# A change to a kernel

A Trainium2 kernel in raw Bass. Each change is traced through the code before it is run; then its result is given, and at the end why.

## The inputs

From the reference program:

~~~python
kernel_name = 'mk_gnn_preln_d1_gnn_r8_4055bd'
_drawn_inputs = setup_inputs
def setup_inputs(seed: int=0):
    np.random.seed(seed)
    _w = jnp.asarray
    def _rec_inputs():
        import jax
        import jax.numpy as jnp
        _gk = jax.random.key(seed)
        x = -0.000202 + 1 * jax.random.normal(jax.random.fold_in(_gk, 1), (6250, 64), jnp.float32)
        src = jax.random.randint(jax.random.fold_in(_gk, 2), (200000,), 0, 6250, jnp.int32)
        dst = jax.random.randint(jax.random.fold_in(_gk, 3), (200000,), 0, 6250, jnp.int32)
        _o = jnp.argsort(dst, stable=True)
        src = src[_o]
        dst = dst[_o]
        edge_attr_64 = jax.random.uniform(jax.random.fold_in(_gk, 12), (200000, 64), jnp.float32, 0.0, 1)
        return (x, src, dst, edge_attr_64)
    x, src, dst, edge_attr_64 = _rec_inputs()
    def _L0_gnn_setup():
        import jax, jax.numpy as jnp
        import numpy as np
        N, E, D, K = (12500, 156250, 64, 64)
        key = jax.random.key(seed)
        ks = jax.random.split(key, 12)
        s = 1.0 / np.sqrt(D)
        return {'x': jax.random.normal(ks[0], (N, D), dtype=jnp.float32), 'i': jax.random.randint(ks[1], (E,), 0, N), 'j': jax.random.randint(ks[2], (E,), 0, N), 'rbf': jax.random.uniform(ks[3], (E, K), dtype=jnp.float32), 'Wf1': jax.random.uniform(ks[4], (D, K), jnp.float32, -s, s), 'bf1': jax.random.uniform(ks[5], (D,), jnp.float32, -s, s), 'Wf2': jax.random.uniform(ks[6], (D, D), jnp.float32, -s, s), 'bf2': jax.random.uniform(ks[7], (D,), jnp.float32, -s, s), 'Wl': jax.random.uniform(ks[8], (D, D), jnp.float32, -s, s), 'bl': jax.random.uniform(ks[9], (D,), jnp.float32, -s, s), 'gamma': jnp.ones((D,), jnp.float32), 'beta': jnp.zeros((D,), jnp.float32)}
    _L0_gnn_all = _L0_gnn_setup()
    _L0_gnn_in = {k: v for k, v in _L0_gnn_all.items() if k in ('Wf1', 'bf1', 'Wf2', 'bf2', 'Wl', 'bl', 'gamma', 'beta')}
    del _L0_gnn_all
    return {'x': x, 'src': src, 'dst': dst, 'edge_attr_64': edge_attr_64, 'L0_gnn_Wf1': _L0_gnn_in['Wf1'], 'L0_gnn_bf1': _L0_gnn_in['bf1'], 'L0_gnn_Wf2': _L0_gnn_in['Wf2'], 'L0_gnn_bf2': _L0_gnn_in['bf2'], 'L0_gnn_Wl': _L0_gnn_in['Wl'], 'L0_gnn_bl': _L0_gnn_in['bl'], 'L0_gnn_gamma': _L0_gnn_in['gamma'], 'L0_gnn_beta': _L0_gnn_in['beta']}
def setup_inputs(seed=0):
    import zlib
    import numpy as np
    out = dict(_drawn_inputs(seed))
    spreads = {'L0_gnn_gamma': (1.0, 0.2), 'L0_gnn_beta': (0.0, 0.1)}
    factors = {}
    for name, (base, spread) in spreads.items():
        noise = np.random.default_rng([zlib.crc32(name.encode()), seed]).standard_normal(out[name].shape)
        drawn = base * np.exp(spread * noise) if base else spread * noise
        out[name] = jnp.asarray(drawn.astype(out[name].dtype))
    for name, factor in factors.items():
        out[name] = (out[name] * factor).astype(out[name].dtype)
    return out
~~~

## The kernel

This version passes the check below. Parts that the changes do not touch are left out, as marked.

~~~python
from contextlib import ExitStack
import concourse.bass as bass
from concourse import mybir
ALU = mybir.AluOpType
ACT = mybir.ActivationFunctionType
AX_X = mybir.AxisListType.X
F32 = mybir.dt.float32
I32 = mybir.dt.int32
I16 = mybir.dt.int16
BF16 = mybir.dt.bfloat16
U32 = mybir.dt.uint32
P = 128
D = 64
NODES = 6250
EDGES = 200000
TILES = 8
# ... lines 17 to 24 stand in the diff
EPS = 1e-5
BATCH = 8
C_IDENT, C_MASK, C_SPARE, C_PLACE = 0, P, 2 * P, 2 * P + 1
CONST_COLS = C_PLACE + 1
# ... lines 29 to 35 stand in the diff
            return ctx.enter_context(nc.sbuf_tensor(name, shape, dt))
        def psum(name, cols=512):
            return ctx.enter_context(nc.psum_tensor(name, [P, cols], F32))
        def sem(name):
            return ctx.enter_context(nc.semaphore(name))
        def pair(make):
            return [make(u) for u in range(2)]
        rows_dram = nc.dram_tensor("id_rows", (UNITS, 2 * TILES * P), I16, kind="Internal").ap()
        wxh_dram = nc.dram_tensor("wxh_rows", (ROWS, D), F32, kind="Internal").ap()
        sums_dram = [nc.dram_tensor(f"sums{j}", (ROWS, D), F32, kind="Internal").ap() for j in range(TILES)]
        x = sb("x", [P, W, D])
        h = sb("h", [P, W, D])
        work = sb("work", [P, W, D])
        square = sb("square", [P, W, D])
        zeros = sb("zeros", [P, W * D])
        stat = sb("stat", [P, 4, W])
# ... lines 52 to 65 stand in the diff
        dst_span = sb("dst_span", [BLOCKS, 3, 2])
        dst_far = sb("dst_far", [BLOCKS, 1])
        scattered = sb("scattered", [1, 1], I32)
        window_rows = sb("window_rows", [P, 2, BLOCKS])
        eps = sb("eps", [P, 1])
        silu_first = sb("silu_first", [P, 1])
        attr = pair(lambda u: sb(f"attr{u}", [P, HALF]))
        index = pair(lambda u: sb(f"index{u}", [P, 2 * TILES], I32))
        rows = pair(lambda u: sb(f"rows{u}", [P, 2 * TILES, P], I16))
        window = pair(lambda u: sb(f"window{u}", [P, D]))
        onehot = pair(lambda u: sb(f"onehot{u}", [P, TILES, P]))
        src = pair(lambda u: sb(f"src{u}", [P, TILES]))
        hidden = pair(lambda u: sb(f"hidden{u}", [P, HALF]))
        gathered = pair(lambda u: sb(f"gathered{u}", [P, TILES, D]))
        msg = pair(lambda u: sb(f"msg{u}", [P, TILES, D]))
# ... lines 81 to 89 stand in the diff
        ps_sum = psum("ps_sum")
        ps_gather = psum("ps_gather")
        ps_turn = pair(lambda s: psum(f"ps_turn{s}"))
        ps_first = psum("ps_first")
        ps_far = psum("ps_far")
        ident = const[:, C_IDENT:C_IDENT + P]
# ... lines 96 to 104 left out
        bl = value[:, V_BL:V_BL + D]
        x_loaded = pair(lambda u: sem(f"x_loaded{u}"))
        const_loaded = sem("const_loaded")
        zeros_ready = sem("zeros_ready")
        eps_ready = sem("eps_ready")
        ln_step = sem("ln_step")
        centred = sem("centred")
        squared = sem("squared")
        variance = sem("variance")
        deviation = sem("deviation")
        h_ready = sem("h_ready")
# ... lines 116 to 118 left out
        wxh_done = sem("wxh_done")
        wxh_ready = sem("wxh_ready")
        wxh_stored = sem("wxh_stored")
        ids_loaded = sem("ids_loaded")
# ... lines 123 to 134 left out
        rows_loaded = pair(lambda u: sem(f"rows_loaded{u}"))
        window_loaded = pair(lambda u: sem(f"window_loaded{u}"))
        onehot_built = pair(lambda u: sem(f"onehot_built{u}"))
        picked = pair(lambda u: sem(f"picked{u}"))
        picked_copied = pair(lambda u: sem(f"picked_copied{u}"))
        attr_loaded = pair(lambda u: sem(f"attr_loaded{u}"))
        index_loaded = pair(lambda u: sem(f"index_loaded{u}"))
        mlp1_done = pair(lambda u: sem(f"mlp1_done{u}"))
        silu_done = pair(lambda u: sem(f"silu_done{u}"))
        src_ready = pair(lambda u: sem(f"src_ready{u}"))
        match_built = pair(lambda u: sem(f"match_built{u}"))
        spare_done = sem("spare_done")
        target_ready = pair(lambda u: sem(f"target_ready{u}"))
        filter_done = pair(lambda u: sem(f"filter_done{u}"))
        gather_done = pair(lambda u: sem(f"gather_done{u}"))
        load_go = sem("load_go")
        window_go = sem("window_go")
        gather_go = sem("gather_go")
        scatter_go = sem("scatter_go")
# ... lines 154 to 160 stand in the diff
        y_done = sem("y_done")
        normal_done = sem("normal_done")
        out_ready = sem("out_ready")
        out_stored = sem("out_stored")
        def node_rows(t):
            return t.rearrange("(p w) d -> p w d", p=P)
        BATCHES = [slice(w0, min(w0 + BATCH, W)) for w0 in range(0, W, BATCH)]
        HALVES = [slice(0, 26), slice(26, W)]
        def size(part):
# ... lines 170 to 175 stand in the diff
            with eng.If(indirect == 0):
                edges(True)
            with eng.Else():
                edges(False)
# ... lines 180 to 240 stand in the diff
            steps = [0]
            def then_next(ins):
                steps[0] += 1
                ins.then_inc(pool_step, 1)
                pool.wait_ge(pool_step, steps[0])
            nc.gpsimd.memset(eps[:], EPS).then_inc(eps_ready, 1)
            nc.gpsimd.memset(ones16[:], 1.0).then_inc(b2_ready, 1)
            nc.gpsimd.memset(zeros[:], 0.0).then_inc(zeros_ready, 1)
            def b2_split():
                pool.wait_ge(b2_loaded, 32)
                rest = b2[:]
                then_next(nc.gpsimd.memset(b2_sum[:], 0.0))
                for n in range(THIRDS):
                    then_next(nc.gpsimd.tensor_copy(b2_part[:], rest))
                    if n < THIRDS - 1:
                        then_next(nc.gpsimd.tensor_tensor(b2_rest[:], rest, b2_part[:], ALU.subtract))
                        rest = b2_rest[:]
# ... lines 258 to 311 stand in the diff
                cols = part.stop - part.start
                pool.wait_ge(normal_done, n + 1)
                then_next(nc.gpsimd.tensor_tensor(work[:, part], work[:, part],
                                                  gamma.rearrange("p (o d) -> p o d", o=1)
                                                  .to_broadcast([P, cols, D]), ALU.mult))
                nc.gpsimd.tensor_tensor(work[:, part], work[:, part], x[:, part], ALU.add).then_inc(out_ready, 1)
# ... lines 318 to 330 stand in the diff
        def project(pe, n):
            cols = size(BATCHES[n])
            pe.wait_ge(hT_ready, n + 1)
            if n >= 2:
                pe.wait_ge(wxh_ready, n - 1)
            for k in range(cols // P):
# ... lines 337 to 348 stand in the diff
                pe.wait_ge(onehot_built[u], b + 1)
                for j in range(TILES):
                    last = nc.tensor.matmul(ps_gather[:, j * D:(j + 1) * D], onehot[u][:, j], window[u][:],
# ... lines 352 to 365 stand in the diff
            for j in range(TILES):
                last = nc.tensor.matmul(ps_sum[:, j * D:(j + 1) * D], last_match[u][:, j], msg[u][:, j],
                                        start=True, stop=True)
            last.then_inc(sum_done[u], 1)
        @block.tensor
        def _(pe):
            pe.wait_ge(const_loaded, 32)
            pe.wait_ge(first_ready, 1)
            for u in range(2):
                last = nc.tensor.transpose(ps_first[:, u * BLOCKS:(u + 1) * BLOCKS],
                                           dst_first[:, u:u + 1].to_broadcast([BLOCKS, P]),
                                           ident[0:BLOCKS, 0:BLOCKS])
            last.then_inc(first_spread, 1)
            pe.wait_ge(far_ready, 1)
            nc.tensor.transpose(ps_far[0:1, 0:BLOCKS], dst_far[:], ident[0:BLOCKS, 0:BLOCKS]).then_inc(far_turned, 1)
            for n, part in enumerate(BATCHES):
                pe.wait_ge(h_ready, n + 1)
                if n >= 2:
                    pe.wait_ge(hT_ready, n - 1)
                for k in range(size(part) // P):
                    last = nc.tensor.transpose(ps_turn[n % 2][:, k * P:(k + 1) * P],
                                               flat(h[:, part.start + 2 * k:part.start + 2 * k + 2, :]), ident)
                last.then_inc(h_turned, 1)
                if n >= 1:
                    project(pe, n - 1)
            project(pe, len(BATCHES) - 1)
            pe.wait_ge(b2_ready, 2)
            pe.wait_ge(wxh_ready, len(BATCHES))
# ... lines 394 to 421 stand in the diff
            act.dma_start(b2[:], b2_in).then_inc(b2_loaded, 16)
            act.dma_start(third[:], third_in).then_inc(b2_loaded, 16)
            act.dma_start(const[:], const_in).then_inc(const_loaded, 16)
            act.dma_start(value[:], value_in).then_inc(const_loaded, 16)
            act.wait_ge(ids_loaded, 16)
            nc.scalar.copy(ids16[:], ids[:]).then_inc(ids16_ready, 1)
            for n, half in enumerate(HALVES):
                act.wait_ge(centred, n + 1)
                nc.scalar.activation(square[:, half], work[:, half], ACT.Square).then_inc(squared, 1)
            act.wait_ge(variance, 1)
            act.wait_ge(eps_ready, 1)
            nc.scalar.activation(stat[:, 3], stat[:, 2], ACT.Sqrt, bias=eps[:], scale=1.0 / D).then_inc(deviation, 1)
            for n, part in enumerate(BATCHES):
                cols = size(part)
                act.wait_ge(h_turned, n + 1)
                if n >= 2:
# ... lines 438 to 472 stand in the diff
                act.dma_start(node_rows(out)[:, BATCHES[n]], work[:, BATCHES[n]]).then_inc(out_stored, 16)
            for n, part in enumerate(BATCHES):
                act.wait_ge(variance, n + 2)
                nc.scalar.activation(stat[:, 3, part], stat[:, 2, part], ACT.Sqrt, bias=eps[:],
                                     scale=1.0 / D).then_inc(deviation, 1)
                if n >= 2:
                    store(n - 2)
            store(len(BATCHES) - 2)
            store(len(BATCHES) - 1)
            act.wait_ge(out_stored, 16 * len(BATCHES))
        @block.vector
        def _(dve):
            steps = [0]
            def then_next(ins):
                steps[0] += 1
                ins.then_inc(ln_step, 1)
                dve.wait_ge(ln_step, steps[0])
            def wide(column, n):
                return column.rearrange("p (w o) -> p w o", o=1).to_broadcast([P, n, D])
            def centre(part, y):
                then_next(nc.vector.tensor_reduce(stat[:, 0, part], y, AX_X, ALU.add))
# ... lines 494 to 504 stand in the diff
            then_next(nc.vector.scalar_tensor_tensor(out=high, in0=high, scalar=1.0 - P, in1=first,
# ... lines 506 to 518 stand in the diff
                                    place, None, ALU.add).then_inc(window_rows_ready, 1)
            dve.wait_ge(far_turned, 1)
# ... lines 521 to 551 stand in the diff
                for j in range(TILES):
                    last = nc.vector.scalar_tensor_tensor(
                        out=last_match[u][:, j], in0=rows[u][:, j, :],
# ... lines 555 to 561 stand in the diff
                    dve.wait_ge(picked_copied[u], b + 1)
                else:
                    dve.wait_ge(gather_done[u], 16 * TILES * (b + 1))
# ... lines 565 to 605 stand in the diff
                nc.vector.tensor_reduce(stat[:, 2, part], square[:, part], AX_X, ALU.add).then_inc(variance, 1)
                dve.wait_ge(deviation, n + 2)
                then_next(nc.vector.reciprocal(stat[:, 0, part], stat[:, 3, part]))
                nc.vector.tensor_tensor(work[:, part], work[:, part], wide(stat[:, 0, part], cols), ALU.mult
                                        ).then_inc(normal_done, 1)
def kernel(**inputs):
    import numpy as np
    import concourse.bacc as bacc
    from concourse.bass_utils import run_bass_kernel_spmd
    def get(name):
        return np.asarray(inputs[name])
    f32 = np.float32
    x = np.zeros((ROWS, D), f32)
    x[:NODES] = get("x")
    attr = np.zeros((UNITS * UNIT, D), f32)
    attr[:EDGES] = get("edge_attr_64")
    attr = np.ascontiguousarray(attr.reshape(UNITS, 2, HALF, D).transpose(0, 1, 3, 2)).reshape(UNITS, P, HALF)
    def by_tile(ids, fill):
        padded = fill.astype(np.int32)
        padded[:EDGES] = ids
        return padded.reshape(UNITS, 2, CHUNKS, P).transpose(0, 3, 2, 1).reshape(UNITS, P, TILES)
    places = np.arange(UNITS * UNIT)
    index = np.ascontiguousarray(np.concatenate(
        [by_tile(get("src"), NODES + places % P), by_tile(get("dst"), np.full_like(places, NODES - 1))], axis=2))
    rows = np.ascontiguousarray(index.transpose(0, 2, 1)).reshape(BLOCKS, 2, 2 * TILES, P)
    const = np.zeros((P, CONST_COLS), f32)
    const[:, C_PLACE] = np.arange(P)
    third = np.eye(THIRDS, dtype=f32)
    const[:, C_IDENT:C_IDENT + P] = np.eye(P)
    const[:, C_MASK:C_MASK + P] = np.triu(np.ones((P, P)))
    const[:, C_SPARE] = NODES + np.arange(P)
    value = np.zeros((P, VALUE_COLS), f32)
    for at, name in ((V_W1, "L0_gnn_Wf1"), (V_W2, "L0_gnn_Wf2"), (V_WL, "L0_gnn_Wl")):
        value[:D, at:at + D] = get(name).T
        value[D:, at + D:at + P] = get(name).T
    value[:, V_GAMMA:V_GAMMA + D] = get("L0_gnn_gamma")
    value[:, V_BETA:V_BETA + D] = get("L0_gnn_beta")
# ... lines 643 to 649 stand in the diff
    args = [nc.dram_tensor(name, a.shape, mybir.dt.from_np(a.dtype), kind="ExternalInput").ap()
            for name, a in arrays.items()]
    out = nc.dram_tensor("out_rows", (ROWS, D), F32, kind="ExternalOutput").ap()
    build(nc, *args, out)
    result = run_bass_kernel_spmd(nc, [arrays], core_ids=[0])
    return result.results[0]["out_rows"][:NODES]
~~~

## The check

Each version is built for the chip and then run in the instruction-level simulator with its race detector on. The run must end, and the outputs must be finite and agree with the reference within bounds. A version can fail by a data race, a semaphore race, a deadlock, NaN or inf, wrong values, a read of memory that it has not written, or a refusal by the build. The simulator fills memory that was never written with NaN and refuses most reads of bytes that still belong to an earlier tile.

## Change 1, to the kernel above

~~~diff
--- before.py
+++ after.py
@@ -17,8 +17,11 @@
 UNIT = TILES * P
 HALF = UNIT // 2
 CHUNKS = TILES // 2
-UNITS = 2 * (-(-EDGES // (2 * UNIT)))
+QUAD = 4
+UNITS = QUAD * (-(-EDGES // (QUAD * UNIT)))
+QUADS = UNITS // QUAD
 BLOCKS = UNITS // 2
+FEW = TILES // 2
 W = -(-(NODES + P) // P)
 W += W % 2
 ROWS = W * P
@@ -29,7 +32,12 @@
 V_W1, V_W2, V_WL, V_GAMMA, V_BETA, V_BL, V_B1 = 0, P, 2 * P, 3 * P, 3 * P + D, 3 * P + 2 * D, 3 * P + 3 * D
 VALUE_COLS = V_B1 + 1
 THIRDS = 3
-B2_COLS = TILES * D
+def scatters(g):
+    held = [j for j in range(TILES) if g * UNIT + (j % 2) * HALF + (j // 2) * P < EDGES]
+    few = g < QUAD or g >= UNITS - QUAD
+    return [(j, j % FEW if few else j) for j in held]
+def landings(a, g):
+    return 16 * sum(to == a for before in range(g) for _, to in scatters(before))
 def build(nc, x_in, attr_in, index_in, rows_in, third_in, const_in, value_in, b2_in, out):
     with ExitStack() as ctx:
         def sb(name, shape, dt=F32):
@@ -52,14 +60,14 @@
         hT = pair(lambda u: sb(f"hT{u}", [P, 512]))
         const = sb("const", [P, CONST_COLS])
         value = sb("value", [P, VALUE_COLS])
-        b2 = sb("b2", [THIRDS, B2_COLS])
+        b2 = sb("b2", [THIRDS, D])
         third = sb("third", [THIRDS, THIRDS])
         ones16 = sb("ones16", [THIRDS, P], BF16)
-        b2_part = sb("b2_part", [THIRDS, TILES * D], BF16)
-        b2_rest = sb("b2_rest", [THIRDS, TILES * D])
-        b2_sum = sb("b2_sum", [THIRDS, TILES * D])
-        b2_row = sb("b2_row", [THIRDS, TILES * D])
-        b2_thirds = sb("b2_thirds", [THIRDS, TILES * D], BF16)
+        b2_part = sb("b2_part", [THIRDS, D], BF16)
+        b2_rest = sb("b2_rest", [THIRDS, D])
+        b2_sum = sb("b2_sum", [THIRDS, D])
+        b2_row = sb("b2_row", [THIRDS, D])
+        b2_thirds = sb("b2_thirds", [THIRDS, D], BF16)
         ids = sb("ids", [BLOCKS, 2, 2 * TILES, P], I32)
         ids16 = sb("ids16", [BLOCKS, 2, 2 * TILES, P], I16)
         dst_first = sb("dst_first", [BLOCKS, 2])
@@ -81,9 +89,10 @@
         last_match = pair(lambda u: sb(f"last_match{u}", [P, TILES, P]))
         matches = pair(lambda u: sb(f"matches{u}", [P, TILES]))
         spare = pair(lambda u: sb(f"spare{u}", [P, TILES]))
-        target = pair(lambda u: sb(f"target{u}", [P, TILES], U32))
-        summed = pair(lambda u: sb(f"summed{u}", [P, TILES, D]))
-        parts = pair(lambda u: sb(f"parts{u}", [P, TILES, BATCH, D]))
+        target = [sb(f"target{q}", [P, TILES], U32) for q in range(QUAD)]
+        summed = [sb(f"summed{q}", [P, TILES, D]) for q in range(QUAD)]
+        parts = pair(lambda u: sb(f"parts{u}", [P, FEW, BATCH, D]))
+        more = [square[:], zeros[:].rearrange("p (w d) -> p w d", d=D)] + [sb(f"more{k}", [P, W, D])[:] for k in range(2)]
         side = pair(lambda u: sb(f"side{u}", [P, BATCH, D]))
         ps_hidden = psum("ps_hidden")
         ps_filter = psum("ps_filter")
@@ -154,7 +163,11 @@
         msg_done = sem("msg_done")
         sum_done = pair(lambda u: sem(f"sum_done{u}"))
         sum_copied = sem("sum_copied")
-        settled = [sem(f"settled{j}") for j in range(TILES)]
+        earlier_landed = sem("earlier_landed")
+        cleared = [sem(f"cleared{a}") for a in range(TILES)]
+        settled = [sem(f"settled{a}") for a in range(TILES)]
+        more_loaded = [sem(f"more_loaded{k}") for k in range(TILES - FEW)]
+        more_added = sem("more_added")
         parts_loaded = pair(lambda u: sem(f"parts_loaded{u}"))
         whole_done = sem("whole_done")
         side_done = sem("side_done")
@@ -170,6 +183,19 @@
             return (part.stop - part.start) * D
         def flat(t):
             return t.rearrange("p w d -> p (w d)")
+        def run_units(eng, step):
+            for t in range(QUAD):
+                step(t, 0)
+            with eng.Fori(0, QUADS - 2) as r:
+                for t in range(QUAD, 2 * QUAD):
+                    step(t, r)
+            for t in range(UNITS - QUAD, UNITS):
+                step(t, 0)
+        def uses(t, r):
+            return 2 * r + t // 2
+        def clear(eng, a):
+            eng.dma_start(node_rows(sums_dram[a]), zeros[:].rearrange("p (w d) -> p w d", d=D)
+                          ).then_inc(cleared[a], 16)
         def choose(eng, edges):
             eng.wait_ge(way_ready, 1)
             indirect = eng.value_load(scattered[0:1, 0:1], min_val=0, max_val=1)
@@ -180,61 +206,77 @@
         block = ctx.enter_context(nc.Block())
         @block.sync
         def _(sp):
-            sp.dma_start(ids[:], rows_in).then_inc(ids_loaded, 16)
             for u in range(2):
                 sp.dma_start(x[:, HALVES[u]], node_rows(x_in)[:, HALVES[u]]).then_inc(x_loaded[u], 16)
-            def load(g, u):
+            sp.dma_start(ids[:], rows_in).then_inc(ids_loaded, 16)
+            def load(t, r=0):
+                u, g = t % 2, QUAD * r + t
                 sp.dma_start(index[u][:], index_in[g]).then_inc(index_loaded[u], 16)
                 sp.dma_start(attr[u][:], attr_in[g]).then_inc(attr_loaded[u], 16)
-            def load_rows(g, u):
+            def load_rows(t, r=0):
+                u, g = t % 2, QUAD * r + t
                 sp.dma_start(rows[u][:].rearrange("p j e -> p (j e)"),
                              rows_dram[bass.ds(g, 1)].to_broadcast([P, 2 * TILES * P])).then_inc(rows_loaded[u], 16)
-            def buffers_free(u, n, windowed):
+            def buffers_free(t, r, windowed):
+                u, n = t % 2, uses(t, r)
                 if not windowed:
                     sp.wait_ge(gather_done[u], 16 * TILES * n)
                 sp.wait_ge(src_ready[u], n)
                 sp.wait_ge(match_built[u], n)
                 sp.wait_ge(mlp1_done[u], n)
                 sp.sem_inc(load_go, 1)
-            def load_window(u, n):
+            def load_window(t, r=0):
+                u, n = t % 2, uses(t, r)
                 sp.wait_ge(index_loaded[u], 16 * (n + 1))
                 sp.wait_ge(picked[u], n)
                 sp.sem_inc(window_go, 1)
                 first = sp.value_load(index[u][0:1, TILES:TILES + 1], min_val=0, max_val=NODES - 1)
                 sp.dma_start(window[u][:], wxh_dram[bass.ds(first, P), :]).then_inc(window_loaded[u], 16)
-            load(0, 0)
-            load(1, 1)
+            load(0)
+            load(1)
+            sp.wait_ge(zeros_ready, 1)
+            clear(sp, 0)
             sp.wait_ge(ids16_ready, 1)
             sp.dma_start(rows_dram.rearrange("(b u) e -> b (u e)", u=2),
                          ids16[:].rearrange("b u j e -> b (u j e)")).then_inc(rows_stored, 16)
             sp.wait_ge(rows_stored, 16)
-            load_rows(0, 0)
-            load_rows(1, 1)
+            load_rows(0)
+            load_rows(1)
             for n, part in enumerate(BATCHES):
                 sp.wait_ge(wxh_ready, n + 1)
                 sp.dma_start(node_rows(wxh_dram)[:, part], square[:, part]).then_inc(wxh_stored, 16)
             sp.wait_ge(wxh_stored, 16 * len(BATCHES))
             def edges(windowed):
                 if windowed:
-                    load_window(0, 0)
-                    load_window(1, 0)
-                with sp.Fori(0, BLOCKS - 1) as b:
-                    for u in range(2):
-                        buffers_free(u, b + 1, windowed)
-                        load(2 * b + 2 + u, u)
-                        load_rows(2 * b + 2 + u, u)
-                        if windowed:
-                            load_window(u, b + 1)
+                    load_window(0)
+                    load_window(1)
+                for a in range(1, FEW):
+                    clear(sp, a)
+                def step(t, r):
+                    buffers_free(t, r, windowed)
+                    load(t, r)
+                    load_rows(t, r)
+                    if windowed:
+                        load_window(t, r)
+                for t in range(2, QUAD):
+                    step(t, 0)
+                for a in range(FEW, TILES):
+                    clear(sp, a)
+                with sp.Fori(0, QUADS - 1) as r:
+                    for t in range(QUAD, 2 * QUAD):
+                        step(t, r)
             choose(sp, edges)
-            for j in range(TILES):
-                sp.wait_ge(settled[j], 16 * (UNITS + 1))
+            for k, a in enumerate(range(FEW, TILES)):
+                sp.wait_ge(settled[a], landings(a, UNITS))
+                sp.dma_start(more[k], node_rows(sums_dram[a])).then_inc(more_loaded[k], 16)
+            for a in range(FEW):
+                sp.wait_ge(settled[a], landings(a, UNITS))
             for n, part in enumerate(BATCHES):
                 if n >= 2:
                     sp.wait_ge(whole_done, n - 1)
                     sp.wait_ge(side_done, n - 1)
-                    sp.wait_ge(y_done, n - 1)
-                for j in range(TILES):
-                    sp.dma_start(parts[n % 2][:, j, 0:part.stop - part.start], node_rows(sums_dram[j])[:, part]
+                for a in range(FEW):
+                    sp.dma_start(parts[n % 2][:, a, 0:part.stop - part.start], node_rows(sums_dram[a])[:, part]
                                  ).then_inc(parts_loaded[n % 2], 16)
         @block.gpsimd
         def _(pool):
@@ -258,54 +300,49 @@
                     then_next(nc.gpsimd.tensor_scalar(b2_row[:], b2_part[:], third[:, n:n + 1], None, ALU.mult))
                     then_next(nc.gpsimd.tensor_tensor(b2_sum[:], b2_sum[:], b2_row[:], ALU.add))
                 nc.gpsimd.tensor_copy(b2_thirds[:], b2_sum[:]).then_inc(b2_ready, 1)
-            def clear(accumulators):
-                for j in accumulators:
-                    pool.dma_start(node_rows(sums_dram[j]), zeros[:].rearrange("p (w d) -> p w d", d=D)
-                                   ).then_inc(settled[j], 16)
-            pool.wait_ge(zeros_ready, 1)
-            clear(range(TILES // 2))
             b2_split()
             pool.wait_ge(centred, len(HALVES))
             pool.wait_ge(const_loaded, 32)
             nc.gpsimd.tensor_tensor(x[:], x[:], beta.rearrange("p (o d) -> p o d", o=1).to_broadcast([P, W, D]),
                                     ALU.add).then_inc(x_beta_done, 1)
-            def gather(u, n):
-                pool.wait_ge(index_loaded[u], 16 * n)
-                pool.wait_ge(sum_done[u], n - 1)
+            def gather(t, r):
+                u, n = t % 2, uses(t, r)
+                pool.wait_ge(index_loaded[u], 16 * (n + 1))
+                pool.wait_ge(sum_done[u], n)
                 pool.sem_inc(gather_go, 1)
                 for j in range(TILES):
                     pool.indirect_dma_start(
                         gathered[u][:, j], None, wxh_dram,
                         bass.IndirectOffsetOnAxis(ap=index[u][:, TILES + j:TILES + j + 1].bitcast(U32), axis=0),
                     ).then_inc(gather_done[u], 16)
-            def scatter(u, n, g):
-                pool.wait_ge(target_ready[u], n)
-                pool.wait_ge(sum_copied, g + 1)
-                for j in range(TILES):
-                    pool.wait_ge(settled[j], 16 * (g + 1))
-                    pool.sem_inc(scatter_go, 1)
+            def scatter(t, r):
+                u, slot = t % 2, t % QUAD
+                pool.wait_ge(target_ready[u], uses(t, r) + 1)
+                pool.wait_ge(sum_copied, QUAD * r + t + 1)
+                tiles = scatters(t)
+                taken = [0] * TILES
+                for k, (j, a) in enumerate(tiles):
+                    if t < QUAD:
+                        pool.wait_ge(cleared[a], 16)
+                    pool.wait_ge(settled[a], 16 * QUAD * r + landings(a, t) + 16 * taken[a])
+                    taken[a] += 1
+                    pool.sem_inc(scatter_go if k < len(tiles) - 1 else earlier_landed, 1)
                     pool.indirect_dma_start(
-                        sums_dram[j], bass.IndirectOffsetOnAxis(ap=target[u][:, j:j + 1], axis=0),
-                        summed[u][:, j], None, compute_op=ALU.add).then_inc(settled[j], 16)
+                        sums_dram[a], bass.IndirectOffsetOnAxis(ap=target[slot][:, j:j + 1], axis=0),
+                        summed[slot][:, j], None, compute_op=ALU.add).then_inc(settled[a], 16)
             pool.wait_ge(wxh_stored, 16 * len(BATCHES))
             def edges(windowed):
-                if windowed:
-                    for u in range(2):
-                        pool.wait_ge(window_loaded[u], 16)
-                else:
-                    gather(0, 1)
-                clear(range(TILES // 2, TILES))
-                with pool.Fori(0, BLOCKS - 1) as b:
+                def step(t, r):
+                    if t == QUAD - 1:
+                        for a in range(FEW, TILES):
+                            pool.wait_ge(cleared[a], 16)
                     if not windowed:
-                        gather(1, b + 1)
-                    scatter(0, b + 1, 2 * b)
-                    if not windowed:
-                        gather(0, b + 2)
-                    scatter(1, b + 1, 2 * b + 1)
-                if not windowed:
-                    gather(1, BLOCKS)
-                scatter(0, BLOCKS, UNITS - 2)
-                scatter(1, BLOCKS, UNITS - 1)
+                        if t == 0:
+                            gather(0, 0)
+                        if t + 1 < UNITS:
+                            gather(t + 1, r)
+                    scatter(t, r)
+                run_units(pool, step)
             choose(pool, edges)
             def finish(n):
                 part = BATCHES[n]
@@ -318,13 +355,11 @@
             pool.wait_ge(x_beta_done, 1)
             for n, part in enumerate(BATCHES):
                 cols = part.stop - part.start
-                pool.wait_ge(parts_loaded[n % 2], 16 * TILES * (n // 2 + 1))
+                pool.wait_ge(parts_loaded[n % 2], 16 * FEW * (n // 2 + 1))
                 if n >= 2:
                     pool.wait_ge(y_done, n - 1)
-                then_next(nc.gpsimd.tensor_tensor(side[n % 2][:, 0:cols], parts[n % 2][:, 4, 0:cols],
-                                                  parts[n % 2][:, 5, 0:cols], ALU.add))
-                nc.gpsimd.tensor_tensor(side[n % 2][:, 0:cols], side[n % 2][:, 0:cols],
-                                        parts[n % 2][:, 6, 0:cols], ALU.add).then_inc(side_done, 1)
+                nc.gpsimd.tensor_tensor(side[n % 2][:, 0:cols], parts[n % 2][:, 2, 0:cols],
+                                        parts[n % 2][:, 3, 0:cols], ALU.add).then_inc(side_done, 1)
                 if n >= 1:
                     finish(n - 1)
             finish(len(BATCHES) - 1)
@@ -337,12 +372,13 @@
                 last = nc.tensor.matmul([ps_hidden, ps_filter][n % 2][:, k * P:(k + 1) * P],
                                         hT[n % 2][:, k * P:(k + 1) * P], wl, start=True, stop=True)
             last.then_inc(wxh_done, 1)
-        def enter_unit(pe, u, b):
+        def enter_unit(pe, t, r=0):
+            u, b = t % 2, uses(t, r)
             pe.wait_ge(attr_loaded[u], 16 * (b + 1))
             pe.wait_ge(silu_done[1 - u], b + u)
             nc.tensor.matmul(ps_hidden[:], w1, attr[u][:], start=True, stop=True).then_inc(mlp1_done[u], 1)
-        def middle_of_unit(pe, u, b, windowed):
-            g = 2 * b + u
+        def middle_of_unit(pe, t, r, windowed):
+            u, b, g = t % 2, uses(t, r), QUAD * r + t
             if windowed:
                 pe.wait_ge(picked_copied[1 - u], b + u)
                 pe.wait_ge(window_loaded[u], 16 * (b + 1))
@@ -352,14 +388,16 @@
                                             start=True, stop=True)
                 last.then_inc(picked[u], 1)
             pe.wait_ge(msg_done, g)
-            nc.tensor.matmul(ps_filter[:], ones16[:], b2_thirds[:], start=True, stop=False)
+            nc.tensor.matmul(ps_filter[:].rearrange("p (j d) -> p j d", d=D), ones16[:],
+                             b2_thirds[:].rearrange("k (o d) -> k o d", o=1).to_broadcast([THIRDS, TILES, D]),
+                             start=True, stop=False)
             pe.wait_ge(silu_done[u], b + 1)
             for k in range(CHUNKS):
                 last = nc.tensor.matmul(ps_filter[:, k * P:(k + 1) * P], hidden[u][:, k * P:(k + 1) * P], w2,
                                         start=False, stop=(k == CHUNKS - 1))
             last.then_inc(filter_done[u], 1)
-        def leave_unit(pe, u, b):
-            g = 2 * b + u
+        def leave_unit(pe, t, r=0):
+            u, b, g = t % 2, uses(t, r), QUAD * r + t
             pe.wait_ge(sum_copied, g)
             pe.wait_ge(msg_done, g + 1)
             pe.wait_ge(match_built[u], b + 1)
@@ -394,28 +432,30 @@
             pe.wait_ge(window_rows_ready, 1)
             pe.wait_ge(way_ready, 1)
             def edges(windowed):
-                enter_unit(pe, 0, 0)
-                middle_of_unit(pe, 0, 0, windowed)
-                enter_unit(pe, 1, 0)
-                with pe.Fori(0, BLOCKS - 1) as b:
-                    for u in range(2):
-                        middle_of_unit(pe, 1 - u, b + u, windowed)
-                        leave_unit(pe, u, b)
-                        enter_unit(pe, u, b + 1)
-                middle_of_unit(pe, 1, BLOCKS - 1, windowed)
-                leave_unit(pe, 0, BLOCKS - 1)
-                leave_unit(pe, 1, BLOCKS - 1)
+                def step(t, r):
+                    if t == 0:
+                        enter_unit(pe, 0)
+                    if t == 1:
+                        leave_unit(pe, 0)
+                    middle_of_unit(pe, t, r, windowed)
+                    if t >= 2:
+                        leave_unit(pe, t - 1, r)
+                    if t + 1 < UNITS:
+                        enter_unit(pe, t + 1, r)
+                run_units(pe, step)
+                leave_unit(pe, UNITS - 1)
             choose(pe, edges)
+            pe.wait_ge(more_added, 1)
             for n, part in enumerate(BATCHES):
                 cols = size(part)
-                pe.wait_ge(parts_loaded[n % 2], 16 * TILES * (n // 2 + 1))
+                pe.wait_ge(parts_loaded[n % 2], 16 * FEW * (n // 2 + 1))
                 if n >= 2:
                     pe.wait_ge(y_done, n - 1)
                 total = [ps_hidden, ps_filter][n % 2][:, 0:cols]
                 nc.tensor.matmul(total, ident, flat(h[:, part]), start=True, stop=False)
-                for j in range(4):
-                    last = nc.tensor.matmul(total, ident, flat(parts[n % 2][:, j, 0:cols // D]),
-                                            start=False, stop=(j == 3))
+                for a in range(2):
+                    last = nc.tensor.matmul(total, ident, flat(parts[n % 2][:, a, 0:cols // D]),
+                                            start=False, stop=(a == 1))
                 last.then_inc(whole_done, 1)
         @block.scalar
         def _(act):
@@ -438,35 +478,37 @@
                     act.wait_ge(wxh_done, n - 1)
                 nc.scalar.copy(hT[n % 2][:, :cols], ps_turn[n % 2][:, :cols]).then_inc(hT_ready, 1)
             nc.scalar.activation(silu_first[:], eps[:], ACT.Silu).then_inc(silu_table, 1)
-            def silu(u, b):
+            def silu(t, r=0):
+                u, b = t % 2, uses(t, r)
                 act.wait_ge(mlp1_done[u], b + 1)
                 act.wait_ge(filter_done[u], b)
                 nc.scalar.activation(hidden[u][:], ps_hidden[:], ACT.Silu, bias=b1).then_inc(silu_done[u], 1)
-            def copy_picked(u, b):
+            def copy_picked(t, r):
+                u, b = t % 2, uses(t, r)
                 act.wait_ge(picked[u], b + 1)
                 act.wait_ge(sum_done[u], b)
                 nc.scalar.copy(gathered[u][:].rearrange("p j d -> p (j d)"), ps_gather[:]
                                ).then_inc(picked_copied[u], 1)
-            def copy_sum(u, b):
+            def copy_sum(t, r=0):
+                u, b, g = t % 2, uses(t, r), QUAD * r + t
                 act.wait_ge(sum_done[u], b + 1)
-                for j in range(TILES):
-                    act.wait_ge(settled[j], 16 * (2 * b + u))
-                nc.scalar.copy(summed[u][:].rearrange("p j d -> p (j d)"), ps_sum[:]).then_inc(sum_copied, 1)
+                if t >= QUAD:
+                    act.wait_ge(earlier_landed, g - QUAD + 2)
+                nc.scalar.copy(summed[t % QUAD][:].rearrange("p j d -> p (j d)"), ps_sum[:]).then_inc(sum_copied, 1)
             def edges(windowed):
-                silu(0, 0)
-                if windowed:
-                    copy_picked(0, 0)
-                silu(1, 0)
-                with act.Fori(0, BLOCKS - 1) as b:
-                    for u in range(2):
-                        if windowed:
-                            copy_picked(1 - u, b + u)
-                        copy_sum(u, b)
-                        silu(u, b + 1)
-                if windowed:
-                    copy_picked(1, BLOCKS - 1)
-                copy_sum(0, BLOCKS - 1)
-                copy_sum(1, BLOCKS - 1)
+                def step(t, r):
+                    if t == 0:
+                        silu(0)
+                    if t == 1:
+                        copy_sum(0)
+                    if windowed:
+                        copy_picked(t, r)
+                    if t >= 2:
+                        copy_sum(t - 1, r)
+                    if t + 1 < UNITS:
+                        silu(t + 1, r)
+                run_units(act, step)
+                copy_sum(UNITS - 1)
             choose(act, edges)
             def store(n):
                 act.wait_ge(out_ready, n + 1)
@@ -494,11 +536,24 @@
                 then_next(nc.vector.tensor_scalar(stat[:, 1, part], stat[:, 0, part], -1.0 / D, None, ALU.mult))
                 return nc.vector.tensor_tensor(work[:, part], y, wide(stat[:, 1, part], part.stop - part.start),
                                                ALU.add)
+            for n, half in enumerate(HALVES):
+                dve.wait_ge(x_loaded[n], 16)
+                centre(half, x[:, half]).then_inc(centred, 1)
             first, low, high, most = dst_first[:], dst_span[:, 0, :], dst_span[:, 1, :], dst_span[:, 2, :]
+            dst = ids[:, :, TILES:2 * TILES, :].rearrange("b u j e -> b u (j e)")
             dve.wait_ge(ids_loaded, 16)
-            dst = ids[:, :, TILES:2 * TILES, :].rearrange("b u j e -> b u (j e)")
             nc.vector.tensor_copy(first, dst[:, :, 0]).then_inc(first_ready, 1)
+            for n, half in enumerate(HALVES):
+                dve.wait_ge(squared, n + 1)
+                last = nc.vector.tensor_reduce(stat[:, 2, half], square[:, half], AX_X, ALU.add)
+            last.then_inc(variance, 1)
             nc.vector.tensor_reduce(low, dst, AX_X, ALU.min)
+            dve.wait_ge(deviation, 1)
+            then_next(nc.vector.reciprocal(stat[:, 0], stat[:, 3]))
+            for part in BATCHES:
+                nc.vector.scalar_tensor_tensor(out=h[:, part], in0=work[:, part], scalar=0.0,
+                                               in1=wide(stat[:, 0, part], part.stop - part.start),
+                                               op0=ALU.max, op1=ALU.mult).then_inc(h_ready, 1)
             then_next(nc.vector.tensor_reduce(high, dst, AX_X, ALU.max))
             dve.wait_ge(first_ready, 1)
             then_next(nc.vector.tensor_tensor(low, first, low, ALU.subtract))
@@ -506,13 +561,13 @@
                                                      op0=ALU.add, op1=ALU.subtract))
             then_next(nc.vector.tensor_tensor(most, low, high, ALU.max))
             nc.vector.tensor_reduce(dst_far[:], most, AX_X, ALU.max).then_inc(far_ready, 1)
-            for n, half in enumerate(HALVES):
-                dve.wait_ge(x_loaded[n], 16)
-                centre(half, x[:, half]).then_inc(centred, 1)
-            for n, half in enumerate(HALVES):
-                dve.wait_ge(squared, n + 1)
-                last = nc.vector.tensor_reduce(stat[:, 2, half], square[:, half], AX_X, ALU.add)
-            last.then_inc(variance, 1)
+            for n, part in enumerate(BATCHES):
+                dve.wait_ge(wxh_done, n + 1)
+                nc.vector.tensor_tensor(square[:, part], [ps_hidden, ps_filter][n % 2][:, 0:size(part)]
+                                        .rearrange("p (w d) -> p w d", d=D),
+                                        bl.rearrange("p (o d) -> p o d", o=1)
+                                        .to_broadcast([P, part.stop - part.start, D]), ALU.add
+                                        ).then_inc(wxh_ready, 1)
             dve.wait_ge(const_loaded, 32)
             dve.wait_ge(first_spread, 1)
             nc.vector.tensor_scalar(window_rows[:].rearrange("p u b -> p (u b)"), ps_first[:, 0:2 * BLOCKS],
@@ -521,31 +576,21 @@
             then_next(nc.vector.tensor_reduce(dst_first[0:1, 0:1], ps_far[0:1, 0:BLOCKS], AX_X, ALU.max))
             nc.vector.tensor_scalar(scattered[:], dst_first[0:1, 0:1], 0.0, None, ALU.is_gt
                                     ).then_inc(way_ready, 1)
-            dve.wait_ge(deviation, 1)
-            then_next(nc.vector.reciprocal(stat[:, 0], stat[:, 3]))
-            for part in BATCHES:
-                nc.vector.scalar_tensor_tensor(out=h[:, part], in0=work[:, part], scalar=0.0,
-                                               in1=wide(stat[:, 0, part], part.stop - part.start),
-                                               op0=ALU.max, op1=ALU.mult).then_inc(h_ready, 1)
-            for n, part in enumerate(BATCHES):
-                dve.wait_ge(wxh_done, n + 1)
-                nc.vector.tensor_tensor(square[:, part], [ps_hidden, ps_filter][n % 2][:, 0:size(part)]
-                                        .rearrange("p (w d) -> p w d", d=D),
-                                        bl.rearrange("p (o d) -> p o d", o=1)
-                                        .to_broadcast([P, part.stop - part.start, D]), ALU.add
-                                        ).then_inc(wxh_ready, 1)
-            def src_columns(u, b):
+            def src_columns(t, r):
+                u, b = t % 2, uses(t, r)
                 dve.wait_ge(index_loaded[u], 16 * (b + 1))
                 dve.wait_ge(target_ready[u], b)
                 nc.vector.tensor_copy(src[u][:], index[u][:, 0:TILES]).then_inc(src_ready[u], 1)
-            def onehots(u, b):
+            def onehots(t, r):
+                u, b = t % 2, uses(t, r)
                 dve.wait_ge(picked[u], b)
                 dve.wait_ge(rows_loaded[u], 16 * (b + 1))
                 nc.vector.tensor_scalar(onehot[u][:].rearrange("p j e -> p (j e)"),
                                         rows[u][:, TILES:2 * TILES, :].rearrange("p j e -> p (j e)"),
                                         window_rows[:, u, bass.ds(b, 1)], None, ALU.is_equal
                                         ).then_inc(onehot_built[u], 1)
-            def last_matches(u, b):
+            def last_matches(t, r):
+                u, b = t % 2, uses(t, r)
                 dve.wait_ge(rows_loaded[u], 16 * (b + 1))
                 dve.wait_ge(src_ready[u], b + 1)
                 dve.wait_ge(sum_done[u], b)
@@ -555,7 +600,13 @@
                         scalar=src[u][:, j:j + 1], in1=mask, op0=ALU.is_equal, op1=ALU.mult,
                         accum_out=matches[u][:, j:j + 1])
                 last.then_inc(match_built[u], 1)
-            def messages(u, b, windowed):
+            def prepare(t, r, windowed):
+                src_columns(t, r)
+                if windowed:
+                    onehots(t, r)
+                last_matches(t, r)
+            def messages(t, r, windowed):
+                u, b = t % 2, uses(t, r)
                 dve.wait_ge(filter_done[u], b + 1)
                 dve.wait_ge(sum_done[u], b)
                 if windowed:
@@ -565,41 +616,42 @@
                 nc.vector.tensor_tensor(msg[u][:].rearrange("p j d -> p (j d)"), ps_filter[:],
                                         gathered[u][:].rearrange("p j d -> p (j d)"), ALU.mult
                                         ).then_inc(msg_done, 1)
-            def targets(u, b):
-                g = 2 * b + u
+            def targets(t, r=0):
+                u, b, g = t % 2, uses(t, r), QUAD * r + t
                 dve.wait_ge(match_built[u], b + 1)
                 nc.vector.tensor_scalar(spare[u][:], matches[u][:], 1.0, spare_row, ALU.is_gt,
                                         ALU.mult).then_inc(spare_done, 1)
                 dve.wait_ge(spare_done, g + 1)
-                for j in range(TILES):
-                    dve.wait_ge(settled[j], 16 * g)
-                nc.vector.tensor_tensor(target[u][:], spare[u][:], src[u][:], ALU.max
+                if t >= QUAD:
+                    dve.wait_ge(earlier_landed, g - QUAD + 2)
+                nc.vector.tensor_tensor(target[t % QUAD][:], spare[u][:], src[u][:], ALU.max
                                         ).then_inc(target_ready[u], 1)
-            def prepare(u, b, windowed):
-                src_columns(u, b)
-                if windowed:
-                    onehots(u, b)
-                last_matches(u, b)
             def edges(windowed):
-                prepare(0, 0, windowed)
-                messages(0, 0, windowed)
-                prepare(1, 0, windowed)
-                with dve.Fori(0, BLOCKS - 1) as b:
-                    for u in range(2):
-                        messages(1 - u, b + u, windowed)
-                        targets(u, b)
-                        prepare(u, b + 1, windowed)
-                messages(1, BLOCKS - 1, windowed)
-                targets(0, BLOCKS - 1)
-                targets(1, BLOCKS - 1)
+                def step(t, r):
+                    if t == 0:
+                        prepare(0, 0, windowed)
+                    messages(t, r, windowed)
+                    if t == 0:
+                        targets(0)
+                    if t >= 2:
+                        targets(t - 1, r)
+                    if t + 1 < UNITS:
+                        prepare(t + 1, r, windowed)
+                run_units(dve, step)
+                targets(UNITS - 1)
             choose(dve, edges)
+            for k in range(TILES - FEW):
+                dve.wait_ge(more_loaded[k], 16)
+                total = nc.vector.tensor_tensor(h[:], h[:], more[k], ALU.add)
+                if k < TILES - FEW - 1:
+                    then_next(total)
+            total.then_inc(more_added, 1)
             for n, part in enumerate(BATCHES):
                 cols = part.stop - part.start
                 dve.wait_ge(whole_done, n + 1)
-                then_next(nc.vector.tensor_tensor(flat(h[:, part]), [ps_hidden, ps_filter][n % 2][:, 0:size(part)],
-                                                  flat(parts[n % 2][:, TILES - 1, 0:cols]), ALU.add))
                 dve.wait_ge(side_done, n + 1)
-                nc.vector.tensor_tensor(h[:, part], h[:, part], side[n % 2][:, 0:cols], ALU.add).then_inc(y_done, 1)
+                nc.vector.tensor_tensor(flat(h[:, part]), [ps_hidden, ps_filter][n % 2][:, 0:size(part)],
+                                        flat(side[n % 2][:, 0:cols]), ALU.add).then_inc(y_done, 1)
                 dve.wait_ge(y_done, n + 1)
                 then_next(centre(part, h[:, part]))
                 then_next(nc.vector.tensor_tensor(square[:, part], work[:, part], work[:, part], ALU.mult))
@@ -643,7 +695,7 @@
     value[:D, V_B1] = get("L0_gnn_bf1")
     value[D:, V_B1] = get("L0_gnn_bf1")
     value[:, V_BL:V_BL + D] = get("L0_gnn_bl")
-    b2 = np.ascontiguousarray(np.tile(get("L0_gnn_bf2"), (THIRDS, TILES)))
+    b2 = np.ascontiguousarray(np.tile(get("L0_gnn_bf2"), (THIRDS, 1)))
     nc = bacc.Bacc("TRN2", target_bir_lowering=False, num_devices=1)
     arrays = {"x_in": x, "attr_in": attr, "index_in": index, "rows_in": rows,
               "third_in": third, "const_in": const, "value_in": value, "b2_in": b2}
~~~

### Trace

1. The hunks in order.
 - Constants: `QUAD = 4`, `UNITS`, `QUADS`, `FEW`; helpers `scatters` and `landings`.
 - `b2*` tiles shrink from 512 columns to 64.
 - `target` and `summed` go from two slots to four; `parts` halves; `more` aliases `square` and `zeros` and adds two `[P, W, D]` tiles.
 - Semaphores: `earlier_landed`, `cleared`, `more_loaded`, `more_added`. Helpers: `run_units`, `uses`, `clear`.
 - SP: clears move here, loads are indexed by `(t, r)`, tail loads of `more`.
 - Pool: `gather` and `scatter` are rewritten, and `side` is now one add.
 - PE: unit functions take `(t, r)`, the bias matmul uses a broadcast operand, the tail sums two parts.
 - ACT: `copy_sum` waits on `earlier_landed` instead of `settled`.
 - DVE: prologue reordered, `targets` rewritten, tail adds `more` into `h`.
 - Host: `b2` is tiled once.

2. Constants. `UNITS` = 4·ceil(200000/4096) = 196, as before (2·98). `QUADS` = 49, `BLOCKS` = 98, `W` = 50, `ROWS` = 6400. `run_units` gives g = 0..3, then r = 0..46 with t = 4..7 (g = 4..191), then t = 192..195 with r = 0. `uses(t, r)` = 2r + t//2 is the old b: g = 4 gives 2, g = 195 gives 97. SP's own loop, r = 0..47, covers g = 4..195. The counts close.

3. Landings. Unit 195 starts at edge 199680 with 320 real edges, so it holds tiles 0, 2, 4, sent to accumulators 0, 2, 0. Units 0..3 send two tiles to each of accumulators 0..3, so `landings(0, 4)` = 128 and `landings(4, 4)` = 0. Each middle unit adds 16 to every accumulator, so `16 * QUAD * r + landings(a, t)` is exact. Two tiles to one accumulator are separated by `16 * taken[a]`. Each accumulator has its own semaphore, and each wait is for the complete total of the DMAs issued so far, so no two of its DMAs are in flight together.

4. Do the clears precede the scatters? `clear(sp, 0)` follows `zeros_ready`. Pool waits `cleared[a]` for 0..3 in units 0..3, and for 4..7 at `t == QUAD - 1`, before unit 4 first uses them. SP reaches the second set of clears after steps t = 2 and 3, whose waits (`src_ready`, `match_built`, `mlp1_done`, with `index_loaded` and `picked` in the windowed branch or `gather_done` in the other) do not need unit 3's scatter. No cycle there.

5. `more` aliases. `more[1]` is `zeros`, read by every clear. SP loads it after `settled[5]` reaches its total; those scatters follow pool's waits on all eight `cleared`. `more[0]` is `square`, whose store SP awaited through `wxh_stored`. The DVE adds wait on each `more_loaded[k]`, and PE waits `more_added` before reading `h`. Closed.

6. Bias matmul. `b2_thirds` as `[3, 8, 64]` with a zero step is 512 moving columns, and the output is one 2 KiB bank. `b2_ready` is awaited at 2. The values match the old tiled row. Legal.

7. First trips in the windowed order.
 - PE: enter 0, middle 0, enter 1, leave 0, middle 1, enter 2, middle 2, leave 1.
 - ACT: silu 0, pick 0, silu 1, sum 0, pick 1, silu 2.
 - DVE: prepare 0, messages 0, targets 0, prepare 1, messages 1, prepare 2.
 
 `last_matches(2)` waits `sum_done[0]` ≥ 1, given by leave 0 in PE's step 1. `src_columns(2)` waits `target_ready[0]` ≥ 1, given in step 0. No cycle is found.

8. DVE prologue. PE waits `far_ready` before the `h` transposes; DVE issues `far_ready` before it waits on `wxh_done`. `bl` is read before DVE's own `const_loaded` wait, but `wxh_done` follows PE's `const_loaded` wait. Closed.

9. What does `earlier_landed` prove? Pool adds one at a unit's last tile, after that tile's `settled` wait and before issuing the last DMA. The value g−2 means unit g−3 has passed all its waits, so unit g−4, the previous user of slot g % 4, has landed. For g = 4: value 2, unit 1 has waited for unit 0. The formula holds when the wait is emitted.

10. Is it emitted on every trip? ACT's `step` calls `copy_sum(t - 1, r)`. The loop body is written once with t = 4..7, so its calls are `copy_sum(3, r)`, `(4, r)`, `(5, r)`, `(6, r)`. Inside, `if t >= QUAD:` tests the Python value t, not g. For t = 3 it is false, so no wait is put in the body at all. At r = 0 this is unit 3, which needs none. At r = 1 it is unit g = 7, writing `summed[3]`, last read by unit 3's scatters. At r = 46 it is g = 187, reusing unit 183's slot.

11. Does another wait order it? `copy_sum(7)` waits only `sum_done[1]` ≥ 4. The preceding `copy_sum(6)` waited `earlier_landed` ≥ 4, which unit 3 raises before it issues its last tile's DMA. So even the issue of that DMA is not ordered before the ACT write. `sum_done` comes from PE's leave 7, which waits on `sum_copied`, `msg_done` and `match_built`, none of which is raised by pool's scatters.

12. Does the branch matter? In the unwindowed branch, `messages(7)` needs `gather(7)`, which pool issues after `scatter(5)`, hence after unit 4 waited for unit 3; that would order it. The inputs sort `dst`, with about 32 edges a node, so a 1024-edge unit spans about 32 nodes, well within a 128-row window. `scattered` is therefore 0, and `edges(True)` runs with no gather on pool. The order is absent.

13. The same in `targets(t - 1, r)` on DVE: `targets(3, r)` lacks its wait, so from r = 1 `target[3]` is rewritten while the earlier indirect DMA may still read its offsets. `match_built` and `spare_done` are DVE's own and prove nothing about pool.

14. A second gap at the end: unit 195 waits `earlier_landed` ≥ 193, given by unit 192, which waits only on accumulators 0..3. Unit 191's DMAs to 4..7 from `summed[3]` are not covered by a wait. Later DMAs on the same queue do complete first; the Trainium skill's DMA page says reads of earlier descriptors on one engine's queue are then finished, so this one is weaker.

15. Space: `more` +25600, `summed` +4096, `target` +64, `parts` −16384, `b2*` −8960: net +4416 bytes, to a total near 195 KB against the roughly 208 KiB that the SBUF page of the Trainium skill gives. It fits.

16. Weighing. The prologue, counts, aliases and space close. The missing wait of steps 10 to 13 exists on every schedule from r = 1: an ACT write of `summed[3]` and a DVE write of `target[3]` against a DMA read that nothing orders. In time the DMA will usually have finished, so values may be right, but a race detector should report it before anything else. The forecast is a data race.

Verdict before the run: it fails with a data race (chance of passing: 4 in 100).

### Result

The version failed with a data race.

~~~text
RaceCondition: Single-core race (core 0)
WRITE(target3) without proper synchronization with prior op READ(target3) that updates settled0 to 128, but this WRITE only waited on settled0 >= 112.
Prior Instruction I-753 :  PL DMACopy out=[dt.float32@sums0_set:[[64, 6400], [1, 64]]] in=[dt.float32@summed3_set+256:[[512, 128], [1, 64]], dt.uint32@target3_set+4:[[8, 128], [1, 1]], R[Pool_last_index_751]] queue=qPoolDynamic mode=Copy oob_is_err=True cce_op=AluOpType.add single_packet=False ant_dge_precooked=False  update:S[settled0]+=16
Current Instruction I-3409 : DVE TensorTensor wait:S[spare_done]>=R[DVE_tmp_3406] out=[dt.uint32@target3_set:[[8, 128], [1, 8]]] in=[dt.float32@spare1_set:[[8, 128], [1, 8]], dt.float32@src1_set:[[8, 128], [1, 8]]] op=AluOpType.max  update:S[target_ready1]++1
Prior Instruction Traceback:
  File
~~~

## Trying a fix

Step 13 found it: I-3409 is `targets(3, 1)`, unit 7; I-753 is unit 3's tile 4, raising `settled0` to 128 after a wait for 112. Step 10's `copy_sum` twin and step 14's uncovered accumulators 4 to 7 need ordering too.

~~~diff
--- before.py
+++ after.py
@@ -334,4 +334,7 @@
             def edges(windowed):
                 def step(t, r):
+                    if t == UNITS - QUAD:
+                        for a in range(FEW, TILES):
+                            pool.wait_ge(settled[a], landings(a, UNITS))
                     if t == QUAD - 1:
                         for a in range(FEW, TILES):
@@ -493,5 +496,5 @@
                 u, b, g = t % 2, uses(t, r), QUAD * r + t
                 act.wait_ge(sum_done[u], b + 1)
-                if t >= QUAD:
+                if t >= QUAD - 1:
                     act.wait_ge(earlier_landed, g - QUAD + 2)
                 nc.scalar.copy(summed[t % QUAD][:].rearrange("p j d -> p (j d)"), ps_sum[:]).then_inc(sum_copied, 1)
@@ -623,5 +626,5 @@
                                         ALU.mult).then_inc(spare_done, 1)
                 dve.wait_ge(spare_done, g + 1)
-                if t >= QUAD:
+                if t >= QUAD - 1:
                     dve.wait_ge(earlier_landed, g - QUAD + 2)
                 nc.vector.tensor_tensor(target[t % QUAD][:], spare[u][:], src[u][:], ALU.max
~~~

For t = 3 the wait becomes 4r + 1. Unit 7 waits for 5, raised after unit 4 saw `settled0` at 128. At r = 0 the value 1 needs only unit 0, so no cycle arises. Before unit 192, Pool waits for 3008 on accumulators 4 to 7, all already issued, which covers unit 195's slot. Space is unchanged. The remaining risk is a second race hidden in the rewritten prologue or tail. Chance of passing: 80 in 100.

The patched version passed the check.

The run confirms that the patched version passes; it was not run on a chip. The two `QUAD - 1` tests cure the fault. The Pool wait before unit 192 likely adds more order than needed. The try's "need ordering too" is too strong for accumulators 4 to 7: unit 192's landed DMAs, later on the same queue and of the same shape, already put unit 191's reads behind them.

## Why change 1 failed

The deciding rule follows from the DMA page of the Trainium skill: a buffer that a DMA reads may be rewritten by compute on another engine than the DMA's issuer only after a wait that shows its reads are over, for instance through its own completion or that of a later DMA on the same engines and queue.

Before the change, `copy_sum` and `targets` each waited on every `settled[j]` for 16 times the unit number. Those waits stood in the code without any test of t.

A chip could be harmed too: the scatter's offsets could change while the DMA still needs them.

The trace in hindsight. The trace reached the real cause. Steps 10, 11 and 13 decided it: "tests the Python value t, not g", and the count of 4 is reached before unit 3's last DMA is issued. The `summed[3]` half was not the pair reported.

Step 9's reason is incomplete: "so unit g−4, the previous user of slot g % 4, has landed" does not follow from the waits on unit g−4's own accumulators for g = 195, since unit 192 waits only on accumulators 0..3; step 14 takes this up.

To carry over. When unrolled steps and a rolled loop share one function, and a call shifted to `t - 1` guards a wait by the Python t, check the first shifted index in the loop body: on later trips it is a reuse of the slot and needs the wait, unless another wait already orders it.
